# A change to a kernel

A Trainium2 kernel in Tile. Each change is traced through the code before it is run; then its result is given, and at the end why.

## The inputs

From the reference program:

~~~python
kernel_name = 'mk_recurrent_d1_jaxref_r4_e15d0d'
_drawn_inputs = setup_inputs
def setup_inputs(seed: int=0):
    np.random.seed(seed)
    _w = jnp.asarray
    def _L0_attn_setup():
        import jax, jax.numpy as jnp
        import numpy as np
        import math
        N_EMBD = 256
        N_HEAD = 16
        HEAD_DIM = N_EMBD // N_HEAD
        BLOCK_SIZE = 512
        ROPE_BASE = 10000.0
        B, T = (4, 512)
        def _rope_cache(n_pos):
            theta = 1.0 / ROPE_BASE ** (jnp.arange(0, HEAD_DIM, 2, dtype=jnp.float32) / HEAD_DIM)
            idx_theta = jnp.arange(n_pos, dtype=jnp.float32)[:, None] * theta[None, :]
            return (jnp.cos(idx_theta), jnp.sin(idx_theta))
        def _apply_rope(x):
            cos, sin = _rope_cache(x.shape[1])
            cos = cos[None, :, None, :]
            sin = sin[None, :, None, :]
            xs = x.reshape(*x.shape[:-1], HEAD_DIM // 2, 2)
            x0, x1 = (xs[..., 0], xs[..., 1])
            out = jnp.stack([x0 * cos - x1 * sin, x1 * cos + x0 * sin], axis=-1)
            return out.reshape(x.shape)
        key = jax.random.key(seed)
        ks = jax.random.split(key, 5)
        x = jax.random.normal(ks[0], (B, T, N_EMBD), dtype=jnp.float32)
        s1 = 1.0 / math.sqrt(N_EMBD)
        W_attn = jax.random.uniform(ks[1], (N_EMBD, 3 * N_EMBD), jnp.float32, -s1, s1)
        b_attn = jax.random.uniform(ks[2], (3 * N_EMBD,), jnp.float32, -s1, s1)
        W_proj = jax.random.uniform(ks[3], (N_EMBD, N_EMBD), jnp.float32, -s1, s1)
        b_proj = jax.random.uniform(ks[4], (N_EMBD,), jnp.float32, -s1, s1)
        return {'x': x, 'W_attn': W_attn, 'b_attn': b_attn, 'W_proj': W_proj, 'b_proj': b_proj}
    _L0_attn_in = _L0_attn_setup()
    def _L0_ffn_setup():
        import jax, jax.numpy as jnp
        import numpy as np
        DIM = 256
        HIDDEN = 768
        SCALE = 1.0 / 127.0
        def _dequant(w_int, dtype):
            return w_int.astype(dtype) * jnp.asarray(SCALE, dtype)
        key = jax.random.key(seed)
        k_x, k_g, k_u, k_d = jax.random.split(key, 4)
        x = jax.random.normal(k_x, (4, 512, DIM), dtype=jnp.float32)
        w_gate = jax.random.randint(k_g, (HIDDEN, DIM), -127, 128, dtype=jnp.int32)
        w_up = jax.random.randint(k_u, (HIDDEN, DIM), -127, 128, dtype=jnp.int32)
        w_down = jax.random.randint(k_d, (DIM, HIDDEN), -127, 128, dtype=jnp.int32)
        return {'x': x, 'w_gate': w_gate, 'w_up': w_up, 'w_down': w_down}
    _L0_ffn_in = _L0_ffn_setup()
    _d = {'L0_attn_x': _L0_attn_in['x'], 'L0_attn_W_attn': _L0_attn_in['W_attn'], 'L0_attn_b_attn': _L0_attn_in['b_attn'], 'L0_attn_W_proj': _L0_attn_in['W_proj'], 'L0_attn_b_proj': _L0_attn_in['b_proj'], 'L0_ffn_w_gate': _L0_ffn_in['w_gate'], 'L0_ffn_w_up': _L0_ffn_in['w_up'], 'L0_ffn_w_down': _L0_ffn_in['w_down']}
    _x0 = _d['L0_attn_x']
    _d['L0_attn_x'] = jax.random.normal(jax.random.fold_in(jax.random.key(seed), 1), (8, 1024, 256), dtype=_x0.dtype)
    del _x0
    return _d
def setup_inputs(seed=0):
    import zlib
    import numpy as np
    out = dict(_drawn_inputs(seed))
    spreads = {}
    factors = {}
    for name, (base, spread) in spreads.items():
        noise = np.random.default_rng([zlib.crc32(name.encode()), seed]).standard_normal(out[name].shape)
        drawn = base * np.exp(spread * noise) if base else spread * noise
        out[name] = jnp.asarray(drawn.astype(out[name].dtype))
    for name, factor in factors.items():
        out[name] = (out[name] * factor).astype(out[name].dtype)
    return out
~~~

## The kernel

This version passes the check below. Lines that stand in the diff are not repeated here, as marked.

~~~python
from contextlib import ExitStack
import concourse.bass as bass
import concourse.tile as tile
from concourse import mybir
from concourse.bass import ts
from concourse.masks import make_identity
from concourse._compat import with_exitstack
F32 = mybir.dt.float32
F32R = mybir.dt.float32r
BF16 = mybir.dt.bfloat16
I32 = mybir.dt.int32
AF = mybir.ActivationFunctionType
ALU = mybir.AluOpType
AX = mybir.AxisListType
P = 128
HEADS = 16
HD = 16
SLOT = 32
VS = HD + 1
GROUPS = HEADS // 4
HALF = 512
PARTS = 4 * HD
ROWS = PARTS + 2
QSCALE = 1.0 / 127.0
LN_EPS = 1e-5
ROPE_BASE = 10000.0
MASKED = -1e30
@with_exitstack
def gated_block_kernel(ctx: ExitStack, tc: tile.TileContext, x, wqk, wv, bv, wp, bp, wg, wu, wd, rope, out):
    nc = tc.nc
    NB, S, C = x.shape
    NT = S // P
    CC = C // P
    HID = wg.shape[1]
    HC = HID // P
    QK = wqk.shape[1]
    QT = HALF // P
    ctx.enter_context(tc.manual_schedule())
    const = ctx.enter_context(tc.tile_pool(name="const", bufs=1))
    xpool = ctx.enter_context(tc.tile_pool(name="xpool", bufs=1))
# ... lines 41 to 64 stand in the diff
    bqk_sb = const.tile([P, QK // P], F32, name="bqk_sb")
    wv_sb = const.tile([P, CC, C], F32, name="wv_sb")
    bv_sb = const.tile([P, C], F32, name="bv_sb")
    wp_sb = const.tile([P, CC, C], F32, name="wp_sb")
    bp_sb = const.tile([P, C], F32, name="bp_sb")
# ... lines 70 to 82 stand in the diff
        cs = sp.tile([P, 2, QK // 2], F32, name="cs")
        nc.sync.dma_start(out=raw, in_=wqk.rearrange("(c p) n -> p c n", p=P))
        nc.scalar.dma_start(out=cs, in_=rope.partition_broadcast(P))
        nc.scalar.dma_start(out=wv_sb, in_=wv.rearrange("(c p) n -> p c n", p=P))
        nc.scalar.dma_start(out=bv_sb, in_=bv.partition_broadcast(P))
        ints = []
        for w, w_sb, name in ((wg, wg_sb, "wgi"), (wu, wu_sb, "wui"), (wd, wd_sb, "wdi")):
            wi = sp.tile([P, *w_sb.shape[1:]], I32, name=name)
            nc.sync.dma_start(out=wi, in_=w.rearrange("(c p) n -> p c n", p=P))
            ints.append((w_sb, wi))
        nc.scalar.dma_start(out=wp_sb, in_=wp.rearrange("(c p) n -> p c n", p=P))
        nc.scalar.dma_start(out=bp_sb, in_=bp.partition_broadcast(P))
        brow = sp.tile([P, QK], F32, name="brow")
        for c in range(CC + 1):
            src = raw[:, c, :].rearrange("p (n two) -> p n two", two=2)
            dst = (wqk_sb[:, c, :] if c < CC else brow).rearrange("p (n two) -> p n two", two=2)
            t0 = sp.tile([P, QK // 2], F32, tag="t0", name=f"t0_{c}")
            t1 = sp.tile([P, QK // 2], F32, tag="t1", name=f"t1_{c}")
            nc.vector.tensor_tensor(dst[:, :, 0], src[:, :, 0], cs[:, 0, :], ALU.mult)
            nc.vector.tensor_tensor(t0, src[:, :, 1], cs[:, 1, :], ALU.mult)
            nc.vector.tensor_tensor(dst[:, :, 0], dst[:, :, 0], t0, ALU.subtract)
# ... lines 104 to 239 stand in the diff
        def weights(self, half, kb, pair):
            lo = max(0, kb * P - half * HALF)
            pw = ps_tile(f"pw_{self.name}_{half}_{kb}_{pair}")
            for i in range(2):
# ... lines 244 to 251 stand in the diff
            e = pe.tile([P, 2, HALF], F32, tag="e", name=f"e_{self.name}_{half}_{kb}_{pair}")
            nc.scalar.activation(e[:, :, lo:], pw[:, :, lo:], AF.Exp)
            if kb * P >= half * HALF:
                nc.gpsimd.affine_select(
                    out=e[:, :, lo : lo + P],
                    in_=e[:, :, lo : lo + P],
                    pattern=[[0, 2], [1, P]],
                    compare_op=ALU.is_ge,
                    fill=0.0,
                    base=0,
# ... lines 262 to 268 stand in the diff
                self.av = ps_av.tile([P, HALF], F32, tag="av", name=f"av_{self.name}_{half}")
            for j in range(4):
# ... lines 271 to 277 stand in the diff
                )
# ... lines 279 to 411 stand in the diff
    import numpy as np
    import concourse.bacc as bacc
    from concourse.bass_utils import run_bass_kernel_spmd
    x = np.ascontiguousarray(L0_attn_x)
    W, bias = np.asarray(L0_attn_W_attn), np.asarray(L0_attn_b_attn)
    C = W.shape[0]
    wqk = np.zeros((C + P, 2 * C), np.float32)
    wqk[:C] = W[:, : 2 * C]
    wqk[C] = bias[: 2 * C]
    theta = np.float32(1.0) / np.float32(ROPE_BASE) ** (np.arange(0, HD, 2, dtype=np.float32) / np.float32(HD))
    angle = np.arange(HEADS, dtype=np.float32)[:, None] * theta[None, :]
    rope = np.zeros((2, 2, HEADS, HD // 2), np.float32)
    rope[0] = np.cos(angle)
    rope[1] = np.sin(angle)
    rope[:, 0] *= np.float32(HD**-0.5)
    arrays = {
        "x": x,
        "wqk": wqk,
        "wv": np.ascontiguousarray(W[:, 2 * C :]),
        "bv": np.ascontiguousarray(bias[2 * C :]),
        "wp": np.ascontiguousarray(L0_attn_W_proj),
        "bp": np.ascontiguousarray(L0_attn_b_proj),
        "wg": np.ascontiguousarray(np.asarray(L0_ffn_w_gate).T),
        "wu": np.ascontiguousarray(np.asarray(L0_ffn_w_up).T),
        "wd": np.ascontiguousarray(np.asarray(L0_ffn_w_down).T),
        "rope": rope.reshape(2, HEADS * HD),
    }
    nc = bacc.Bacc("TRN2", target_bir_lowering=False, num_devices=1, dynamic_dma_scratch_size=2048)
    args = [
        nc.dram_tensor(f"in_{name}", a.shape, mybir.dt.from_np(a.dtype), kind="ExternalInput").ap()
        for name, a in arrays.items()
    ]
    args.append(nc.dram_tensor("out_0", x.shape, F32, kind="ExternalOutput").ap())
    with tile.TileContext(nc) as tc:
        gated_block_kernel(tc, *args)
    r = run_bass_kernel_spmd(nc, [{f"in_{name}": a for name, a in arrays.items()}], core_ids=[0])
    return r.results[0]["out_0"]
~~~

## The check

Each version is built for the chip and then run in the instruction-level simulator with its race detector on. The run must end, and the outputs must be finite and agree with the reference within bounds. A version can fail by a data race, a semaphore race, a deadlock, NaN or inf, wrong values, a read of memory that it has not written, or a refusal by the build. The simulator fills memory that was never written with NaN and refuses most reads of bytes that still belong to an earlier tile. Tile gives a tile its slot at its first write; tiles of one tag take their slots in the order in which the code first writes them, while other ready work may be reordered; a deadlock over slots is found when the kernel is built.

## Change 1, to the kernel above

~~~diff
--- before.py
+++ after.py
@@ -41,24 +41,20 @@
     ps = ctx.enter_context(tc.tile_pool(name="ps", bufs=3, space=bass.MemoryType.PSUM))
     ps_av = ctx.enter_context(tc.tile_pool(name="ps_av", bufs=2, space=bass.MemoryType.PSUM))
     dram = ctx.enter_context(tc.tile_pool(name="dram", bufs=2, space=bass.MemoryType.DRAM))
-    def ps_tile(name):
-        return ps.tile([P, 2, HALF], F32, tag="ps", name=name)
-    def load_x(b):
-        t = xpool.tile([P, NT, C], F32, tag="x", name=f"x_{b}")
-        nc.sync.dma_start(out=t, in_=x[b].rearrange("(t p) d -> p t d", p=P))
-        return t
-    xs = {0: load_x(0)}
     ident = const.tile([P, P], F32, name="ident")
     make_identity(nc, ident)
-    ident_b = const.tile([P, P], BF16, name="ident_b")
-    make_identity(nc, ident_b)
-    mask_q = const.tile([P, P], BF16, name="mask_q")
+    mask_q = const.tile([P, S], BF16, name="mask_q")
     nc.gpsimd.memset(mask_q, 0.0)
     nc.gpsimd.affine_select(
-        out=mask_q, in_=mask_q, pattern=[[-1, P]], compare_op=ALU.is_ge, fill=MASKED, base=0, channel_multiplier=1
+        out=mask_q[:, S - P :],
+        in_=mask_q[:, S - P :],
+        pattern=[[-1, P]],
+        compare_op=ALU.is_ge,
+        fill=MASKED,
+        base=0,
+        channel_multiplier=1,
     )
-    eps = const.tile([P, 1], F32, name="eps")
-    nc.gpsimd.memset(eps, LN_EPS)
+    trash = const.tile([P, S], BF16, name="trash")
     one = const.tile([1, 1], F32, name="one")
     nc.gpsimd.memset(one, 1.0)
     wqk_sb = const.tile([P, CC, QK], F32, name="wqk_sb")
@@ -70,13 +66,17 @@
     wg_sb = const.tile([P, CC, HID], F32, name="wg_sb")
     wu_sb = const.tile([P, CC, HID], F32, name="wu_sb")
     wd_sb = const.tile([P, HC, C], F32, name="wd_sb")
-    v_sb = const.tile([P, NT, HEADS * VS + SLOT - VS], F32, name="v_sb")
-    nc.gpsimd.memset(v_sb, 1.0)
+    vs = []
+    for i in range(2):
+        v = const.tile([P, NT, HEADS * VS + SLOT - VS], F32, name=f"v_sb_{i}")
+        nc.gpsimd.memset(v, 1.0)
+        vs.append(v)
     stacks = []
     for i in range(2):
-        q_st = const.tile([ROWS, 4, S], F32R, name=f"q_st_{i}")
-        k_st = const.tile([ROWS, 4, S], F32R, name=f"k_st_{i}")
-        nc.gpsimd.memset(k_st[PARTS:, :, :].bitcast(F32), 1.0)
+        q_st = [const.tile([ROWS, 4, HALF], F32R, name=f"q_st_{i}_{half}") for half in range(2)]
+        k_st = [const.tile([ROWS, 4, HALF], F32R, name=f"k_st_{i}_{half}") for half in range(2)]
+        for t in k_st:
+            nc.gpsimd.memset(t[PARTS:, :, :].bitcast(F32), 1.0)
         stacks.append((q_st, k_st))
     with tc.tile_pool(name="setup", bufs=1) as sp:
         raw = sp.tile([P, CC + 1, QK], F32, name="raw")
@@ -104,136 +104,286 @@
             nc.gpsimd.tensor_tensor(dst[:, :, 1], src[:, :, 1], cs[:, 0, :], ALU.mult)
             nc.gpsimd.tensor_tensor(t1, src[:, :, 0], cs[:, 1, :], ALU.mult)
             nc.gpsimd.tensor_tensor(dst[:, :, 1], dst[:, :, 1], t1, ALU.add)
-        pb = ps_tile("pb")
+        pb = ps.tile([P, 2, HALF], F32, tag="ps", name="pb")
         for i in range(QK // P):
             nc.tensor.matmul(pb[:, 0, i : i + 1], brow[0:1, ts(i, P)], one, start=True, stop=True)
         nc.vector.tensor_copy(bqk_sb, pb[:, 0, : QK // P])
         for w_sb, wi in ints:
             nc.vector.tensor_copy(w_sb, wi)
+        for t in (wp_sb, bp_sb):
+            nc.vector.tensor_scalar(t, t, QSCALE / 2, None, ALU.mult)
     p1 = ctx.enter_context(tc.tile_pool(name="p1", bufs=1))
     p2 = ctx.enter_context(tc.tile_pool(name="p2", bufs=2))
-    p3 = ctx.enter_context(tc.tile_pool(name="p3", bufs=3))
     pe = ctx.enter_context(tc.tile_pool(name="pe", bufs=6))
-    def layer_norm(b):
-        xt = xs[b]
-        mv = p2.tile([P, NT, 2], F32, tag="mv", name=f"mv_{b}")
-        for t in range(NT):
+    later = []
+    allocated = [0]
+    def flush(age=0):
+        while later and allocated[0] - later[0][0] >= age:
+            later.pop(0)[1]()
+    def ps_tile(name):
+        flush(2)
+        allocated[0] += 1
+        return ps.tile([P, 2, HALF], F32, tag="ps", name=name)
+    def defer(work):
+        later.append((allocated[0], work))
+    def load_x(b):
+        t = xpool.tile([P, NT, C], F32, tag="x", name=f"x_{b}")
+        nc.sync.dma_start(out=t, in_=x[b].rearrange("(t p) d -> p t d", p=P))
+        xs[b] = t
+    def norm_steps(b):
+        stats = {}
+        def one(t):
+            if t == 0:
+                stats["mv"] = p2.tile([P, NT, 2], F32, tag="mv", name=f"mv_{b}")
             st = p2.tile([P, 6], F32, tag="st", name=f"st_{b}_{t}")
-            nc.vector.bn_stats(out=st, in_=xt[:, t, :])
-            nc.vector.bn_aggr(out=mv[:, t, :], in_=st)
-        rstd = p2.tile([P, NT], F32, tag="rstd", name=f"rstd_{b}")
-        nc.scalar.activation(rstd, mv[:, :, 1], AF.Sqrt, bias=eps)
-        nc.vector.reciprocal(rstd, rstd)
-        for t in range(NT):
-            nc.vector.tensor_scalar(
-                xt[:, t, :], xt[:, t, :], mv[:, t, 0:1], rstd[:, t : t + 1], ALU.subtract, ALU.mult
-            )
-    def project_in(b):
-        xn = xs[b]
-        xnT = p1.tile([P, CC, S], F32, tag="xnT", name=f"xnT_{b}")
-        for c in range(CC):
-            pt = ps_tile(f"pxt_{b}_{c}")
+            nc.vector.bn_stats(out=st, in_=xs[b][:, t, :])
+            nc.vector.bn_aggr(out=stats["mv"][:, t, :], in_=st)
+        def root():
+            var = p2.tile([P, NT], F32, tag="var", name=f"var_{b}")
+            rstd = p2.tile([P, NT], F32, tag="rstd", name=f"rstd_{b}")
+            t = p2.tile([P, NT], F32, tag="newton", name=f"newton_{b}")
+            nc.vector.tensor_scalar(var, stats["mv"][:, :, 1], LN_EPS, None, ALU.add)
+            nc.vector.tensor_scalar(rstd, var, -0.5, None, ALU.pow)
+            nc.vector.tensor_tensor(t, rstd, rstd, ALU.mult)
+            nc.vector.scalar_tensor_tensor(t, t, -0.5, var, ALU.mult, ALU.mult)
+            nc.vector.scalar_tensor_tensor(rstd, t, 1.5, rstd, ALU.add, ALU.mult)
+            for i in range(NT):
+                nc.gpsimd.tensor_scalar(
+                    xs[b][:, i, :],
+                    xs[b][:, i, :],
+                    stats["mv"][:, i, 0:1],
+                    rstd[:, i : i + 1],
+                    ALU.subtract,
+                    ALU.mult,
+                )
+        return [lambda t=t: one(t) for t in range(NT)] + [root]
+    QU = S // 4
+    PIECE = 4 * HALF / 2.4e3
+    class Batch:
+        def __init__(self, b):
+            self.b = b
+            self.hs = {}
+        def transposes(self, c):
+            if c == 0:
+                self.xnT = p2.tile([P, CC, S], F32, tag="xnT", name=f"xnT_{self.b}")
+            pt = ps_tile(f"pxt_{self.b}_{c}")
             for t in range(NT):
-                nc.tensor.transpose(pt[:, t // QT, ts(t % QT, P)], xn[:, t, ts(c, P)], ident)
-            nc.scalar.copy(xnT[:, c, :], pt.rearrange("p a n -> p (a n)"))
-        qk = dram.tile([2, 2, HEADS, HD, S], F32, tag="qk", name=f"qk_{b}")
-        for n in range(HEADS * HD // P):
-            for which in range(2):
-                i = which * (QK // 2 // P) + n
-                pt = ps_tile(f"pqk_{b}_{i}")
-                for c in range(CC):
-                    for h in range(2):
-                        nc.tensor.matmul(
-                            pt[:, h, :],
-                            wqk_sb[:, c, ts(i, P)],
-                            xnT[:, c, ts(h, HALF)],
-                            start=(c == 0),
-                            stop=(c == CC - 1),
-                        )
-                flat = pt.rearrange("p a n -> p (a n)")
-                high = p2.tile([P, S], F32R, tag="high", name=f"high_{b}_{i}")
-                low = p2.tile([P, S], F32R, tag="low", name=f"low_{b}_{i}")
-                nc.scalar.activation(high, flat, AF.Identity, bias=bqk_sb[:, i : i + 1])
+                nc.tensor.transpose(pt[:, t // QT, ts(t % QT, P)], xs[self.b][:, t, ts(c, P)], ident)
+            nc.scalar.copy(self.xnT[:, c, :], pt.rearrange("p a n -> p (a n)"))
+        def project_qk(self, n, which, half):
+            b = self.b
+            if (n, which, half) == (0, 0, 0):
+                self.qk = dram.tile([2, 2, HEADS, HD, S], F32, tag="qk", name=f"qk_{b}")
+            i = which * (QK // 2 // P) + n
+            pt = ps_tile(f"pqk_{b}_{i}_{half}")
+            for c in range(CC):
+                nc.tensor.matmul(
+                    pt[:, 0, :],
+                    wqk_sb[:, c, ts(i, P)],
+                    self.xnT[:, c, ts(half, HALF)],
+                    start=(c == 0),
+                    stop=(c == CC - 1),
+                )
+            high = p2.tile([P, HALF], F32R, tag="high", name=f"high_{b}_{i}_{half}")
+            nc.scalar.activation(high, pt[:, 0, :], AF.Identity, bias=bqk_sb[:, i : i + 1])
+            def rest():
+                low = p2.tile([P, HALF], F32R, tag="low", name=f"low_{b}_{i}_{half}")
                 nc.vector.scalar_tensor_tensor(
-                    low, flat, bqk_sb[:, i : i + 1], high.bitcast(F32), ALU.add, ALU.subtract
+                    low, pt[:, 0, :], bqk_sb[:, i : i + 1], high.bitcast(F32), ALU.add, ALU.subtract
                 )
                 for part, t in enumerate((high, low)):
                     nc.sync.dma_start(
-                        out=qk[which, part, ts(n, P // HD)].rearrange("h d s -> (h d) s"), in_=t.bitcast(F32)
+                        out=self.qk[which, part, ts(n, P // HD), :, ts(half, HALF)].rearrange("h d s -> (h d) s"),
+                        in_=t.bitcast(F32),
                     )
-        for t2 in range(NT // 2):
+            defer(rest)
+        def project_v(self, t2):
+            b = self.b
+            if t2 == 0:
+                self.v = vs[b % 2]
             pt = ps_tile(f"pv_{b}_{t2}")
             for i in range(2):
                 for c in range(CC):
                     nc.tensor.matmul(
                         pt[:, i, :C],
-                        xnT[:, c, ts(2 * t2 + i, P)],
+                        self.xnT[:, c, ts(2 * t2 + i, P)],
                         wv_sb[:, c, :],
                         start=(c == 0),
                         stop=(c == CC - 1),
                     )
-            nc.vector.tensor_tensor(
-                v_sb[:, ts(t2, 2), : HEADS * VS].rearrange("p t (h s) -> p t h s", s=VS)[:, :, :, :HD],
-                pt[:, :, :C].rearrange("p t (h d) -> p t h d", d=HD),
-                bv_sb.rearrange("p (h d) -> p h d", d=HD)[:, None, :, :].to_broadcast([P, 2, HEADS, HD]),
-                ALU.add,
+            defer(
+                lambda: nc.vector.tensor_tensor(
+                    self.v[:, ts(t2, 2), : HEADS * VS].rearrange("p t (h s) -> p t h s", s=VS)[:, :, :, :HD],
+                    pt[:, :, :C].rearrange("p t (h d) -> p t h d", d=HD),
+                    bv_sb.rearrange("p (h d) -> p h d", d=HD)[:, None, :, :].to_broadcast([P, 2, HEADS, HD]),
+                    ALU.add,
+                )
             )
-        return xnT, qk
+        def project_in(self):
+            pieces = [(0.9, lambda c=c: self.transposes(c)) for c in range(CC)]
+            for n in range(HEADS * HD // P):
+                for which in range(2):
+                    for half in range(2):
+                        pieces.append((2 * PIECE, lambda a=(n, which, half): self.project_qk(*a)))
+            pieces += [(2 * PIECE, lambda t2=t2: self.project_v(t2)) for t2 in range(NT // 2)]
+            return pieces
+        def hidden(self, quarter, hc):
+            b = self.b
+            pt = ps_tile(f"pf_{b}_{quarter}_{hc}")
+            for i, w in ((0, wg_sb), (1, wu_sb)):
+                for c in range(CC):
+                    nc.tensor.matmul(
+                        pt[:, i, :QU],
+                        w[:, c, ts(hc, P)],
+                        self.xnT[:, c, ts(quarter, QU)],
+                        start=(c == 0),
+                        stop=(c == CC - 1),
+                    )
+            th = p2.tile([P, QU], F32, tag="th", name=f"th_{b}_{quarter}_{hc}")
+            nc.scalar.activation(th, pt[:, 0, :QU], AF.Tanh, scale=QSCALE / 2)
+            def rest():
+                h = p1.tile([P, QU], F32, tag="h", name=f"h_{b}_{quarter}_{hc}", bufs=HC + 2)
+                nc.vector.scalar_tensor_tensor(th, th, 1.0, pt[:, 0, :QU], ALU.add, ALU.mult)
+                nc.vector.scalar_tensor_tensor(h, pt[:, 1, :QU], QSCALE * QSCALE / 2, th, ALU.mult, ALU.mult)
+                self.hs[quarter, hc] = h
+            defer(rest)
+        def down(self, t):
+            b = self.b
+            if t == 0:
+                self.gate = p1.tile([P, NT, C], F32, tag="gate", name=f"gate_{b}")
+            quarter, i = t // 2, t % 2
+            pt = ps_tile(f"pd_{b}_{t}")
+            for hc in range(HC):
+                nc.tensor.matmul(
+                    pt[:, 0, :C],
+                    self.hs[quarter, hc][:, ts(i, P)],
+                    wd_sb[:, hc, :],
+                    start=(hc == 0),
+                    stop=(hc == HC - 1),
+                )
+            th = p2.tile([P, C], F32, tag="th", name=f"tg_{b}_{t}")
+            nc.scalar.activation(th, pt[:, 0, :C], AF.Tanh, scale=QSCALE / 2)
+            defer(
+                lambda: nc.vector.scalar_tensor_tensor(
+                    self.gate[:, t, :], th, 1.0, pt[:, 0, :C], ALU.add, ALU.mult
+                )
+            )
+        def feed_forward(self):
+            pieces = []
+            downs = []
+            for quarter in range(4):
+                for hc in range(HC):
+                    pieces.append((2 * PIECE, lambda a=(quarter, hc): self.hidden(*a)))
+                    if hc >= 1 and downs:
+                        pieces.append(downs.pop(0))
+                downs += [(3 * PIECE, lambda t=2 * quarter + i: self.down(t)) for i in range(2)]
+            return pieces + downs
+        def transpose_y(self, half):
+            b = self.b
+            py = ps_tile(f"pyt_{b}_{half}")
+            for c in range(CC):
+                for i in range(QT):
+                    nc.tensor.transpose(py[:, c, ts(i, P)], self.y[half][:, i, ts(c, P)], ident)
+            yT = p1.tile([P, CC, HALF], F32, tag="yT", name=f"yT_{b}_{half}", bufs=2)
+            nc.scalar.copy(yT, py)
+            self.yT[half] = yT
+            res = p2.tile([P, QT, C], F32, tag="res", name=f"res_{b}_{half}")
+            nc.sync.dma_start(out=res, in_=x[b, ts(half, HALF), :].rearrange("(t p) d -> p t d", p=P))
+            self.res[half] = res
+        def project_out(self, t2):
+            b = self.b
+            half, at = t2 // 2, 2 * (t2 % 2)
+            pt = ps_tile(f"po_{b}_{t2}")
+            for i in range(2):
+                for c in range(CC):
+                    nc.tensor.matmul(
+                        pt[:, i, :C],
+                        self.yT[half][:, c, ts(at + i, P)],
+                        wp_sb[:, c, :],
+                        start=(c == 0),
+                        stop=(c == CC - 1),
+                    )
+            def rest():
+                res = self.res[half]
+                o = p1.tile([P, 2, C], F32, tag="o", name=f"o_{b}_{t2}")
+                nc.vector.tensor_tensor(
+                    o, pt[:, :, :C], bp_sb[:, None, :].to_broadcast([P, 2, C]), ALU.add
+                )
+                nc.gpsimd.tensor_tensor(o, o, self.gate[:, ts(t2, 2), :], ALU.mult)
+                nc.gpsimd.tensor_tensor(res[:, at : at + 2, :], res[:, at : at + 2, :], o, ALU.add)
+            defer(rest)
+        def store(self, half):
+            nc.sync.dma_start(
+                out=out[self.b, ts(half, HALF), :].rearrange("(t p) d -> p t d", p=P), in_=self.res[half]
+            )
+        def project(self):
+            self.yT, self.res = {}, {}
+            pieces = [(0.9, lambda half=half: self.transpose_y(half)) for half in range(2)]
+            pieces += [(2 * PIECE, lambda t2=t2: self.project_out(t2)) for t2 in range(NT // 2)]
+            return pieces
     class Group:
-        def __init__(self, b, g, qk):
-            self.name = f"{b}_{g}"
-            self.g = g
-            self.q_st, self.k_st = stacks[(b * GROUPS + g) % 2]
-            heads = ts(g, 4)
-            nc.gpsimd.memset(self.q_st[PARTS:, :, :].bitcast(F32), 0.0)
+        def __init__(self, batch, g):
+            self.batch, self.g = batch, g
+            self.name = f"{batch.b}_{g}"
+            self.q_st, self.k_st = stacks[(batch.b * GROUPS + g) % 2]
+            self.top = p2.tile([P, NT, 4], F32, tag="top", name=f"top_{self.name}")
+            self.av = None
+        def load(self, which, half):
+            st = (self.q_st, self.k_st)[which][half]
             for part in range(2):
                 for copy in range(2):
-                    for st, which, block in ((self.q_st, 0, 2 * part + copy), (self.k_st, 1, 2 * copy + part)):
-                        nc.sync.dma_start(
-                            out=st[ts(block, HD), :, :].bitcast(F32),
-                            in_=qk[which, part, heads].rearrange("h d s -> d h s"),
-                        )
-            self.top = p2.tile([P, NT, 4], F32, tag="top", name=f"top_{self.name}")
-            self.av = None
+                    block = 2 * copy + part if which else 2 * part + copy
+                    nc.sync.dma_start(
+                        out=st[ts(block, HD), :, :].bitcast(F32),
+                        in_=self.batch.qk[which, part, ts(self.g, 4), :, ts(half, HALF)].rearrange("h d s -> d h s"),
+                    )
         def maxima_units(self):
             return [(qt, j) for qt in range(NT) for j in range(0, 4, 2 if qt < QT else 1)]
         def maxima(self, qt, j):
+            half, at = qt // QT, ts(qt % QT, P)
             n = (qt + 1) * P
             pm = ps_tile(f"pm_{self.name}_{qt}_{j}")
-            cols = n if qt < QT else n // 2
             for i in range(2):
-                head, at = (j + i, 0) if qt < QT else (j, i * cols)
-                diagonal = qt < QT or i == 1
+                head = j if half else j + i
+                cols = n - half * HALF if i == half or not half else HALF
                 nc.tensor.matmul(
                     pm[:, i, :cols],
-                    self.q_st[:, head, ts(qt, P)],
-                    self.k_st[:, head, at : at + cols],
+                    self.q_st[half][:PARTS, head, at],
+                    self.k_st[i if half else 0][:PARTS, head, :cols],
                     start=True,
-                    stop=not diagonal,
-                )
-                if diagonal:
-                    nc.tensor.matmul(pm[:, i, cols - P : cols], ident_b, mask_q, start=False, stop=True)
-            if qt < QT:
-                nc.vector.tensor_reduce(self.top[:, qt, j : j + 2], pm[:, :, :cols], AX.X, ALU.max, negate=True)
-            else:
-                nc.vector.tensor_reduce(self.top[:, qt, j : j + 1], pm[:, :, :cols], AX.XY, ALU.max, negate=True)
+                    stop=True,
+                )
+            for head, scores in (
+                [(j, pm.rearrange("p a n -> p (a n)")[:, :n])] if half else [(j + i, pm[:, i, :n]) for i in range(2)]
+            ):
+                nc.vector.tensor_tensor_reduce(
+                    trash[:, :n],
+                    scores,
+                    mask_q[:, S - n :],
+                    1.0,
+                    MASKED,
+                    ALU.add,
+                    ALU.max,
+                    self.top[:, qt, head : head + 1],
+                )
+            flush()
         def shift_queries(self, half):
             here = ts(half, QT)
             parts = p2.tile([P, QT, 2, 4], F32R, tag="parts", name=f"parts_{self.name}_{half}")
-            nc.vector.tensor_copy(parts[:, :, 0, :], self.top[:, here, :])
-            nc.vector.tensor_tensor(
-                parts[:, :, 1, :], self.top[:, here, :], parts[:, :, 0, :].bitcast(F32), ALU.subtract
+            nc.vector.tensor_scalar(parts[:, :, 0, :], self.top[:, here, :], -1.0, None, ALU.mult)
+            nc.vector.scalar_tensor_tensor(
+                parts[:, :, 1, :], self.top[:, here, :], -1.0, parts[:, :, 0, :].bitcast(F32), ALU.mult, ALU.subtract
             )
             pt = ps_av.tile([P, HALF], F32, tag="av", name=f"pq_{self.name}_{half}")
             for i in range(QT):
                 nc.tensor.transpose(
                     pt[:8, ts(i, P)], parts[:, i].rearrange("p r h -> p (r h)").bitcast(F32), ident
                 )
-            rows = p2.tile([8, HALF], F32, tag="rows", name=f"rows_{self.name}_{half}")
-            nc.vector.tensor_copy(rows, pt[:8, :])
+            rows = p1.tile([8, HALF], F32, tag="rows", name=f"rows_{self.name}_{half}")
+            nc.scalar.copy(rows, pt[:8, :])
             for r in range(2):
                 nc.sync.dma_start(
-                    out=self.q_st[PARTS + r : PARTS + r + 1, :, ts(half, HALF)].bitcast(F32), in_=rows[ts(r, 4), :]
+                    out=self.q_st[half][PARTS + r : PARTS + r + 1, :, :].bitcast(F32), in_=rows[ts(r, 4), :]
                 )
         def weight_steps(self):
             return [(half, kb) for half in range(2) for kb in range((half + 1) * QT)]
@@ -244,8 +394,8 @@
                 head = 2 * pair + i
                 nc.tensor.matmul(
                     pw[:, i, lo:],
-                    self.k_st[:, head, ts(kb, P)],
-                    self.q_st[:, head, half * HALF + lo : (half + 1) * HALF],
+                    self.k_st[kb // QT][:, head, ts(kb % QT, P)],
+                    self.q_st[half][:, head, lo:],
                     start=True,
                     stop=True,
                 )
@@ -262,7 +412,7 @@
                     channel_multiplier=-1,
                 )
             return e
-        def values(self, y, half, kb, es):
+        def values(self, half, kb, es):
             lo = max(0, kb * P - half * HALF)
             last = (half + 1) * QT - 1
             if kb == 0:
@@ -271,7 +421,7 @@
                 at = (4 * self.g + j) * VS
                 nc.tensor.matmul(
                     self.av[ts(j, SLOT), lo:],
-                    v_sb[:, kb, at : at + SLOT],
+                    self.batch.v[:, kb, at : at + SLOT],
                     es[j // 2][:, j % 2, lo:],
                     start=(kb == 0),
                     stop=(kb == last),
@@ -279,133 +429,142 @@
             if kb != last:
                 return None
             avs = p2.tile([P, HALF], F32, tag="avs", name=f"avs_{self.name}_{half}")
-            nc.vector.tensor_copy(avs, self.av)
-            return lambda: self.finish(y, half, avs)
-        def finish(self, y, half, avs):
+            nc.scalar.copy(avs, self.av)
+            return lambda: self.finish(half, avs)
+        def finish(self, half, avs):
+            if self.g == 0:
+                self.batch.y = getattr(self.batch, "y", {})
+                self.batch.y[half] = p2.tile([P, QT, C], F32, tag="y", name=f"y_{self.batch.b}_{half}")
             pt = ps_av.tile([P, QT, 4, SLOT], F32, tag="av", name=f"py_{self.name}_{half}")
             for i in range(QT):
                 nc.tensor.transpose(pt[:, i].rearrange("p h s -> p (h s)"), avs[:, ts(i, P)], ident)
             rec = p2.tile([P, QT, 4], F32, tag="rec", name=f"rec_{self.name}_{half}")
             nc.vector.reciprocal(rec, pt[:, :, :, HD])
             nc.vector.tensor_tensor(
-                y[:, ts(half, QT), ts(self.g, 4 * HD)].rearrange("p t (h d) -> p t h d", d=HD),
+                self.batch.y[half][:, :, ts(self.g, 4 * HD)].rearrange("p t (h d) -> p t h d", d=HD),
                 pt[:, :, :, :HD],
                 rec[:, :, :, None].to_broadcast([P, QT, 4, HD]),
                 ALU.mult,
             )
-    MAXIMA = (0, 0, 2, 2, 3, 3, 3, 3, 3, 3, 2, 0)
-    def attention(b, group, qk):
-        y = p1.tile([P, NT, C], F32, tag="y", name=f"y_{b}")
-        waiting, endings = [], []
-        def add_values(count):
-            for _ in range(count):
-                of, half, kb, es = waiting.pop(0)
-                ending = of.values(y, half, kb, es)
-                if ending:
-                    endings.append(ending)
+    STEPS = 3 * QT
+    MAXIMA = (3, 3, 2, 1, 1, 2, 2, 2, 2, 2, 2, 2)
+    waiting, endings = [], []
+    def add_values(count):
+        for _ in range(count):
+            of, half, kb, es = waiting.pop(0)
+            ending = of.values(half, kb, es)
+            if ending:
+                endings.append(ending)
+    def attention(groups, at, fill, vector):
+        group = groups[at]
+        after = groups[at + 1] if at + 1 < len(groups) else None
+        loaded = groups[at + 2] if at + 2 < len(groups) else None
+        units = after.maxima_units() if after else []
+        for n, (half, kb) in enumerate(group.weight_steps()):
+            now = units[: MAXIMA[n]]
+            units = units[MAXIMA[n] :]
+            if n == 5 and after:
+                after.shift_queries(0)
+            es = [group.weights(half, kb, 0)]
+            if now:
+                after.maxima(*now.pop(0))
+            es.append(group.weights(half, kb, 1))
+            fill(n)
+            while now:
+                after.maxima(*now.pop(0))
+            flush()
+            if n == 1:
+                group.shift_queries(1)
+            if endings:
+                endings.pop(0)()
+            waiting.append((group, half, kb, es))
+            if len(waiting) == 3:
+                add_values(2)
+            if vector:
+                vector.pop(0)()
+            if loaded:
+                if n == QT - 1:
+                    loaded.load(0, 0)
+                elif n == 2 * QT - 1:
+                    loaded.load(1, 0)
+                elif n == STEPS - 1:
+                    loaded.load(0, 1)
+                    loaded.load(1, 1)
+    def run(pieces):
+        for _, piece in pieces:
+            piece()
+    xs = {}
+    batches = [Batch(b) for b in range(NB)]
+    groups = [None] * (NB * GROUPS)
+    def open_group(i):
+        if i < len(groups):
+            groups[i] = Group(batches[i // GROUPS], i % GROUPS)
+    load_x(0)
+    for work in norm_steps(0):
+        work()
+    run(batches[0].project_in())
+    flush()
+    load_x(1)
+    for i in range(2):
+        open_group(i)
+        for half in range(2):
+            for which in range(2):
+                groups[i].load(which, half)
+    rest = batches[0].feed_forward()
+    run(rest[:8])
+    rest = rest[8:]
+    units = groups[0].maxima_units()
+    for n, unit in enumerate(units):
+        groups[0].maxima(*unit)
+        if n % 4 == 3:
+            run(rest[:1])
+            rest = rest[1:]
+        if n == 12:
+            groups[0].shift_queries(0)
+    flush()
+    vector = norm_steps(1)
+    for work in vector:
+        work()
+    stored = []
+    for b in range(NB):
+        fillers = []
+        if b:
+            fillers += batches[b - 1].project()
+        if b + 1 < NB:
+            fillers += batches[b + 1].project_in()
+        fillers += rest if b == 0 else batches[b].feed_forward()
+        rate = sum(us for us, _ in fillers) / (GROUPS * STEPS)
+        spent = [0.0, 0]
+        done = b - 1
+        x_at = (6 if b else 0) + CC
+        def fill(n, fillers=fillers, rate=rate, spent=spent, b=b, x_at=x_at):
+            allowed = (spent[1] + 1) * rate
+            spent[1] += 1
+            while fillers and spent[0] + fillers[0][0] / 2 <= allowed:
+                us, piece = fillers.pop(0)
+                spent[0] += us
+                piece()
+            if spent[1] == STEPS and b:
+                for half in range(2):
+                    batches[b - 1].store(half)
+            if spent[1] == STEPS + 1 and b + 2 < NB:
+                load_x(b + 2)
+                vectors.extend([lambda: None] * STEPS + norm_steps(b + 2))
+        vectors = []
         for g in range(GROUPS):
-            after, units = None, []
-            for n, (half, kb) in enumerate(group.weight_steps()):
-                if n == 1:
-                    group.shift_queries(1)
-                now = units[: MAXIMA[n]]
-                units = units[MAXIMA[n] :]
-                es = [group.weights(half, kb, 0)]
-                for unit in now[:1]:
-                    after.maxima(*unit)
-                es.append(group.weights(half, kb, 1))
-                for unit in now[1:]:
-                    after.maxima(*unit)
-                if endings:
-                    endings.pop(0)()
-                if n == 0 and g + 1 < GROUPS:
-                    after = Group(b, g + 1, qk)
-                    units = after.maxima_units()
-                if n == 8 and after is not None:
-                    after.shift_queries(0)
-                waiting.append((group, half, kb, es))
-                if len(waiting) == 3:
-                    add_values(2)
-            group = after
-        while waiting:
-            add_values(1)
-        while endings:
-            endings.pop(0)()
-        return y
-    def feed_forward(b, xnT, group):
-        gate = p1.tile([P, NT, C], F32, tag="gate", name=f"gate_{b}")
-        units = group.maxima_units()
-        QU = S // 4
-        for quarter in range(4):
-            hs = []
-            for hc in range(HC):
-                pt = ps_tile(f"pf_{b}_{quarter}_{hc}")
-                for i, w in ((0, wg_sb), (1, wu_sb)):
-                    for c in range(CC):
-                        nc.tensor.matmul(
-                            pt[:, i, :QU],
-                            w[:, c, ts(hc, P)],
-                            xnT[:, c, ts(quarter, QU)],
-                            start=(c == 0),
-                            stop=(c == CC - 1),
-                        )
-                sg = p2.tile([P, QU], F32, tag="sg", name=f"sg_{b}_{quarter}_{hc}")
-                nc.scalar.activation(sg, pt[:, 0, :QU], AF.Silu, scale=QSCALE)
-                h = p1.tile([P, QU], F32, tag="h", name=f"h_{b}_{quarter}_{hc}", bufs=HC + 2)
-                nc.vector.scalar_tensor_tensor(h, pt[:, 1, :QU], QSCALE, sg, ALU.mult, ALU.mult)
-                hs.append(h)
-                if quarter:
-                    group.maxima(*units.pop(0))
-            for i in range(QU // P):
-                t = quarter * (QU // P) + i
-                pt = ps_tile(f"pd_{b}_{t}")
-                for hc in range(HC):
-                    nc.tensor.matmul(
-                        pt[:, 0, :C], hs[hc][:, ts(i, P)], wd_sb[:, hc, :], start=(hc == 0), stop=(hc == HC - 1)
-                    )
-                nc.scalar.activation(gate[:, t, :], pt[:, 0, :C], AF.Silu, scale=QSCALE)
-                if quarter:
-                    group.maxima(*units.pop(0))
-            if quarter == 2:
-                group.shift_queries(0)
-        return gate
-    def project_out(b, y, gate):
-        for half in range(2):
-            rows = x[b, ts(half, HALF), :].rearrange("(t p) d -> p t d", p=P)
-            res = p2.tile([P, QT, C], F32, tag="res", name=f"res_{b}_{half}")
-            nc.sync.dma_start(out=res, in_=rows)
-            py = ps_tile(f"pyt_{b}_{half}")
-            for c in range(CC):
-                for i in range(QT):
-                    nc.tensor.transpose(py[:, c, ts(i, P)], y[:, half * QT + i, ts(c, P)], ident)
-            yT = p2.tile([P, CC, HALF], F32, tag="yT", name=f"yT_{b}_{half}")
-            nc.scalar.copy(yT, py)
-            for i in range(QT):
-                t = half * QT + i
-                pt = ps_tile(f"po_{b}_{t}")
-                for c in range(CC):
-                    nc.tensor.matmul(
-                        pt[:, 0, :C], yT[:, c, ts(i, P)], wp_sb[:, c, :], start=(c == 0), stop=(c == CC - 1)
-                    )
-                o = p3.tile([P, C], F32, tag="o", name=f"o_{b}_{t}")
-                nc.vector.tensor_tensor(o, pt[:, 0, :C], bp_sb, ALU.add)
-                nc.gpsimd.tensor_tensor(o, o, gate[:, t, :], ALU.mult)
-                nc.gpsimd.tensor_tensor(res[:, i, :], res[:, i, :], o, ALU.add)
-            nc.sync.dma_start(out=out[b, ts(half, HALF), :].rearrange("(t p) d -> p t d", p=P), in_=res)
-    layer_norm(0)
-    done = None
-    for b in range(NB):
-        xnT, qk = project_in(b)
-        group = Group(b, 0, qk)
-        if done is not None:
-            project_out(*done)
-        if b + 1 < NB:
-            xs[b + 1] = load_x(b + 1)
-        gate = feed_forward(b, xnT, group)
-        if b + 1 < NB:
-            layer_norm(b + 1)
-        done = b, attention(b, group, qk), gate
-    project_out(*done)
+            i = b * GROUPS + g
+            open_group(i + 2)
+            attention(groups, i, fill, vectors)
+            groups[i] = None
+        run(fillers)
+    while waiting:
+        add_values(1)
+    while endings:
+        endings.pop(0)()
+    run(batches[-1].project())
+    flush()
+    for half in range(2):
+        batches[-1].store(half)
 def kernel(
     L0_attn_x, L0_attn_W_attn, L0_attn_b_attn, L0_attn_W_proj, L0_attn_b_proj, L0_ffn_w_gate, L0_ffn_w_up, L0_ffn_w_down
 ):
~~~

### Trace

1. Hunks in order.
   - Setup: `mask_q` becomes [128,1024] BF16 and `trash` is added. `ident_b` and `eps` go. `v_sb` becomes two tiles `vs`, and the stacks are split by half into `q_st[half]` and `k_st[half]`.
   - Weights: `wp_sb` and `bp_sb` are scaled by `QSCALE / 2`, and `p3` goes.
   - `defer`/`flush` are added around the three slots of tag "ps".
   - LayerNorm uses `pow` plus one Newton step. A class `Batch` cuts projections, feed-forward and output into pieces.
   - `Group`: the maxima use `tensor_tensor_reduce` on rows `[:PARTS]`, and the q-row memset goes. Weights index by half, and `finish` writes `batch.y[half]`.
   - Driver: pieces are issued from `fill` inside attention steps, and `waiting` and `endings` now live across groups and batches.

2. Space, in bytes per partition.
   - const: 4640 (ident, mask, trash, one) + 4096 + 32 + 2048 + 1024 + 2048 + 1024 + 18432 (wg, wu, wd) + 18368 (`vs`) + 65536 (stacks) = 117248.
   - xpool 8192; p1 8192 + 8192 + 8192 + 2048 + 2048 = 28672; p2 2 x 24064 = 48128; pe 24576. The total is 226816.
   - The Trainium skill gives 224 KiB = 229376 per partition. With `dynamic_dma_scratch_size=2048` taken off, 227328 remain. The total fits by 512 bytes if that setting is the whole reserve. PSUM holds 3 x 2 + 2 = 8 banks, which is full and legal.

3. Are the q rows 64 and 65 unwritten, now that the memset of `q_st[PARTS:]` is gone? The maxima read `self.q_st[half][:PARTS, head, at]` only. The weights read all 66 rows, after `shift_queries(half)` has sent both rows by DMA. For half 1 that call is at n == 1, while half-1 weights start at n == 4. For half 0 of the next group it is at n == 5, when 3+3+2 = 8 units, all of half 0, are done. The k rows keep their memset to 1.0. Closed.

4. Maxima arithmetic. At qt=0, n=128, each i writes 128 columns of its own bank. At qt=5, n=768, i=0 writes 512 columns from `k_st[0]` and i=1 writes 256 from `k_st[1]`; the flattened `[:n]` is contiguous. `mask_q[:, S - n :]` puts the triangular 128 columns last. One input is PSUM and the other SBUF, within VectorE's limit of one PSUM tensor input. The accumulator output is F32. The negation moved to `-1.0` in `shift_queries`. Values agree.

5. Scaling. `(th+1)*raw` times `QSCALE*QSCALE/2` times up equals silu(g)·u. The gate lacks `QSCALE/2`, which is in `wp_sb` and `bp_sb`. LayerNorm: t = -0.5·r²·var, and r·(t+1.5) is Newton for the inverse root. Closed.

6. Deferred readers against tag "ps". Work deferred at count k runs by `flush(2)` at the latest before tile k+3 is taken, so with three slots no tile is reused ahead of its own readers in code order. `hs[3,5]` must exist before `down(6)`. The issue thresholds of those two pieces differ by 0.853 + 1.28 = 2.13, above the largest rate (1.92, step 8), so they fall into different `fill` calls and the `flush()` after the first one registers it. Closed.

7. Tag "h" has `bufs=HC + 2` = 8. In the opening, `run(rest[:8])` issues h00..h05, h10, h11. Then n=3 issues down(0), n=7 issues hidden(1,2) and n=11 issues down(1). The `flush()` ending maxima unit 8 emits the ninth h write while down(1), still a reader of h00..h05, comes later. That write waits for down(1).
   - Does PE reach down(1)? If VectorE keeps code order, pf_0_1_2, pm 9 and pm 10 hold all three "ps" slots, and pm 11 cannot start ahead of down(1): a cycle.
   - If ready reductions may pass the waiting write, pm 9 to 11 drain and down(1) runs.
   - The printed lines show `tc.manual_schedule()` but not whether it forbids that passing. This is a possible deadlock, not a certain one.

8. Who writes `batch.y[1]` before `transpose_y(1)`? Count `waiting` over the global step s. Each step appends one, and at length 3 two are taken. s=0 leaves 1, s=1 leaves 2, s=2 leaves 1, s=3 leaves 2; so every odd s leaves 2. A batch has 4 x 12 = 48 steps, s = 0..47. After s=47 two remain: group 3, half 1, kb 6 and 7.
   - At s=48 (batch 1, group 0, n=0) the order is: weights, maxima, `fill(n)`, more maxima, `flush()`, `endings.pop`, append, `add_values(2)`. Only that last call issues kb=7 and adds the ending. It runs at s=49, where `finish` writes `self.batch.y[half][:, :, ts(self.g, 4 * HD)]`, columns 192:256 for g=3.
   - What does `fill(0)` of batch 1 issue at s=48? `fillers += batches[b - 1].project()` comes first, so the pieces are transpose_y(0) and transpose_y(1), 0.9 each. With PIECE = 2048/2400 = 0.853, the sum is 1.8 + 4·1.707 = 8.63 (project), 1.8 + 12·1.707 = 22.28 (project_in), and 24·1.707 + 8·2.56 = 61.44 (feed-forward); 92.35 / 48 = 1.924.
   - First test: 0 + 0.45 <= 1.924, so transpose_y(0) is issued. Second test: 0.9 + 0.45 = 1.35 <= 1.924, so transpose_y(1) is issued in the same `fill`. Third: 1.8 + 0.853 = 2.65 stops.

9. What does that piece read? `self.y[half][:, i, ts(c, P)]` with half=1, c=1 covers columns 128:256 of y_0_1. Columns 192:256 have no writer in the code so far; the only writer is traced at s=49. Dependencies follow code order, so the later write becomes a write-after-read and gives the transpose nothing to wait for. No memset covers y. Tile y_0_1 is the second tile in a two-slot tag, so its last 64 columns hold never-written bytes or bytes left from another tile. Half 0 is safe: its last values were at kb=3, many steps before.

10. Does another place close this? The `endings.pop` at s=48 comes after `fill`, and the list gains the needed ending later still. In batch 7 the rate is (8.63+61.44)/48 = 1.46, still above 1.35, so every batch handover repeats it. Only the final `run(batches[-1].project())` drains `waiting` and `endings` first.

11. Remaining places. `gate` has one slot: project_out(b) is in the filler list ahead of down(b+1), in order. x: `load_x(b + 2)` comes at step 49 of batch b, after the transposes of b+1. `vs[b % 2]`: project_v(b+1) writes the other buffer. No new fault there.

12. Weighing. The read of y_b_1 columns 192:256 ahead of their only writer follows from printed arithmetic and holds under any legal reordering. The slot cycle of step 7 would be met at build, earlier, but only if vector work keeps strict code order. The certain fault ranks first: the forecast is a read of unwritten or stale bytes, with deadlock as the main alternative.

Verdict before the run: it reads memory that it has not written, or goes out of bounds (chance of passing: 4 in 100).

### Result

The version deadlocked.

~~~text
DeadlockException: Deadlock detected!
Tile h_0_1_2_511 (needed by I-513, InstTensorScalarPtr from kernel.py::247) is waiting for a slot of tag 'h' of pool 'p1' (bufs=8); all of that tag's slots are held by h_0_0_0_390, h_0_0_1_400, h_0_0_2_410, h_0_0_3_420, h_0_0_4_430, h_0_0_5_440, h_0_1_0_448, h_0_1_1_451.
Tile pm_0_0_4_3_522 (needed by I-523, InstMatmult from kernel.py::349) is waiting for a slot of tag 'ps' of pool 'ps' (bufs=3); all of that tag's slots are held by pf_0_1_2_500, pm_0_0_4_1_514, pm_0_0_4_2_518.
If the tiles on a line above must be live at the same time, raise bufs= for their tag or give some of them another tag.
  line 604, in kernel: with tile.TileContext(nc) as tc:
~~~

## Trying a fix

Step 7 found it: `h_0_1_2` (I-513) waits for `down(1)`, while `pf_0_1_2`, `pm_0_0_4_1` and `pm_0_0_4_2` block `pm_0_0_4_3`. Both downs must precede the ninth write; a ninth buffer needs 1024 bytes. Steps 8 and 9's early `transpose_y(1)` is delayed too.

~~~diff
--- before.py
+++ after.py
@@ -275,6 +275,7 @@
                 for hc in range(HC):
                     pieces.append((2 * PIECE, lambda a=(quarter, hc): self.hidden(*a)))
-                    if hc >= 1 and downs:
-                        pieces.append(downs.pop(0))
+                    if hc == 1:
+                        pieces += downs
+                        downs = []
                 downs += [(3 * PIECE, lambda t=2 * quarter + i: self.down(t)) for i in range(2)]
             return pieces + downs
@@ -319,6 +320,8 @@
         def project(self):
             self.yT, self.res = {}, {}
-            pieces = [(0.9, lambda half=half: self.transpose_y(half)) for half in range(2)]
-            pieces += [(2 * PIECE, lambda t2=t2: self.project_out(t2)) for t2 in range(NT // 2)]
+            pieces = []
+            for half in range(2):
+                pieces.append((0.9, lambda half=half: self.transpose_y(half)))
+                pieces += [(2 * PIECE, lambda t2=t2: self.project_out(t2)) for t2 in (2 * half, 2 * half + 1)]
             return pieces
     class Group:
~~~

Eight h tiles now suffice, because both readers of the old quarter precede the ninth write. `transpose_y(1)` has threshold 4.313 + 0.45 = 4.76, above 2 x 1.924, so it is issued at n == 2 or later, after `finish` at n == 1. Batch 7, at 1.46, is later still. Space is unchanged. The risk is another slot cycle or a value fault in the unexecuted remainder, since the build stopped early. Chance of passing: 77 in 100.

The patched version was refused by the build.

~~~text
DOES NOT COMPILE: (TensorScalarPtr: I-203)Source Kernel "kernel:"File "kernel.py",line 146 [INTERNAL_ERROR] [NCC_IXCG864] ISA check failed
 6# 0x0000557BC46E159B in bin/walrus_driver
[cut]
~~~

### A second try, on top of the first

The first try's fault no longer shows: no slot message appears, and the build reached code generation, where another fault now shows. The cut message names one TensorScalarPtr, I-203, at line 146, with `ISA check failed`. Counting from the hunk that starts at 104 puts `nc.vector.tensor_scalar(rstd, var, -0.5, None, ALU.pow)` on 146; the same count puts the h write on 247, as the first message did. Line 145 has the same form with `ALU.add` and is not named, so `ALU.pow` is the likely refused part. The change brought it in place of Sqrt and reciprocal. No other printed line uses it. A repair can supply the inverse root of `var`, which already holds `LN_EPS`, without that operation. A Sqrt activation without a bias, then `reciprocal`, supplies it; the Newton lines stay.

~~~diff
--- before.py
+++ after.py
@@ -144,5 +144,6 @@
             t = p2.tile([P, NT], F32, tag="newton", name=f"newton_{b}")
             nc.vector.tensor_scalar(var, stats["mv"][:, :, 1], LN_EPS, None, ALU.add)
-            nc.vector.tensor_scalar(rstd, var, -0.5, None, ALU.pow)
+            nc.scalar.activation(rstd, var, AF.Sqrt)
+            nc.vector.reciprocal(rstd, rstd)
             nc.vector.tensor_tensor(t, rstd, rstd, ALU.mult)
             nc.vector.scalar_tensor_tensor(t, t, -0.5, var, ALU.mult, ALU.mult)
~~~

The version before the change built and passed with Sqrt and `reciprocal`, and the Newton step refines the same start value. No space is added. `root()` always runs after a flush, so no deferred reader of a `th` tile stands behind the new wait on ScalarE. The remaining risk is another instruction that the code generator refuses, such as `tensor_tensor_reduce` or the GpSimd `tensor_scalar`, since the message names only one, and the simulated run is still unseen. Chance of passing: 68 in 100.

The patched version passed the check.

The run confirms that the two patches, three hunks in all, together pass; the patched version was not run on a chip. They cure both refusals. The `transpose_y(1)` hunk was tested by no run alone, and no run showed the early read. Given up is an inverse root kept off ScalarE: `AF.Sqrt` returns. "`root()` always runs after a flush" is false: `norm_steps(0)` runs before the first `flush()`, with nothing deferred.

## Why change 1 failed

The deciding rule comes from the message: both slot waits stand together, so the later reductions did not overtake the blocked vector write. With `if hc == 1: pieces += downs`, the pieces need at most 6+2 `h` tiles at once. Before the change the same `bufs=HC + 2` sufficed, because both downs followed the six hidden tiles before the next quarter began.

The second fault is one of encoding: ordering the instructions does not show that each can be encoded, and code generation checks that only afterwards. Replacing the `ALU.pow` line alone let the version pass, so the refusal went with that line. Before the change the root came from `AF.Sqrt` and `reciprocal`, which had built.

On a chip. The build stops while the instructions are being ordered, so no program exists and nothing reaches a chip.

The trace in hindsight. Step 7 traced the exact cycle, then weakened it: "This is a possible deadlock, not a certain one." Step 12 ranked it below the `y` read. The unchecked assumption was that ready reductions might pass the waiting write. A cycle met at build also comes before any read in a run, so the later fault could not be met first.

Step 5 closed LayerNorm on its arithmetic and never asked whether the build accepts `ALU.pow`. The deadlock hid that refusal until the first patch.

Steps 8 to 10 recount correctly, but that read was never run. The patched version lacks it by arithmetic: the threshold of `transpose_y(1)` is 4.76, first reached in the third `fill`, s=50, after `finish` at s=49. In batch 7 it is reached in the fourth.

Step 11 misplaced `load_x(b + 2)`: with `STEPS = 3 * QT` = 12, the test `spent[1] == STEPS + 1` is met at the thirteenth `fill` of batch b, not at step 49. Its conclusion stands, because both transposes of b+1 are issued by the sixth `fill`.

To carry over. When pieces are interleaved under manual scheduling, count the tiles of each tag live up to their last reader in issue order. If the count exceeds `bufs`, check whether that reader sits behind work needing slots that the blocked engine must free, and rank such a build-time cycle ahead of any run-time fault. Treat an operation new to the kernel as a separate build risk, even where its arithmetic is right.
